# A change to a kernel

A Trainium2 kernel in raw Bass. Each change is traced through the code before it is run; then its result is given, and at the end why.

## The inputs

From the reference program:

~~~python
kernel_name = 'mk_flamingo_gated_d1_seqx_r8_1472a2'
~~~

The reference program's inputs, by name, type and shape:

~~~text
x: float32 [4, 256, 256]
ctx_2048: float32 [4, 1601, 256]
g_xattn: float32 [1]
g_ffn: float32 [1]
L0_xattn_Wq: float32 [256, 256]
L0_xattn_bq: float32 [256]
L0_xattn_Wkv: float32 [256, 512]
L0_xattn_bkv: float32 [512]
L0_xattn_Wp: float32 [256, 256]
L0_xattn_bp: float32 [256]
L0_ffn_router_w: float32 [64, 256]
L0_ffn_gate_up_proj: float32 [64, 128, 256]
L0_ffn_down_proj: float32 [64, 256, 64]
L0_ffn_shared_gate_w: float32 [64, 256]
L0_ffn_shared_up_w: float32 [64, 256]
L0_ffn_shared_down_w: float32 [256, 64]
L0_ffn_shared_expert_gate_w: float32 [1, 256]
~~~

## The kernel

This version passes the check below. Parts that the changes do not touch are left out, as marked.

~~~python
from contextlib import ExitStack
import concourse.bass as bass
from concourse import mybir
F32 = mybir.dt.float32
F32R = mybir.dt.float32r
BF16 = mybir.dt.bfloat16
U8 = mybir.dt.uint8
U32 = mybir.dt.uint32
ALU = mybir.AluOpType
ACT = mybir.ActivationFunctionType
AX = mybir.AxisListType
P = 128
D = 256
KD = D // P
H = 16
HD = D // H
NQ = 1024
QT = NQ // P
NK = 6404
KC = 512
NKC = NK // KC
TAIL = NK - NKC * KC
TAILW = TAIL // 4
VT = 4 * (NKC + 1)
PARTS = 3
QR = PARTS * HD
HP = 64
SC = 1024
SCS = [(a, min(SC, NK - a)) for a in range(0, NK, SC)]
NSC = len(SCS)
UNITS = H * QT
STEPS = UNITS // 2
WG = 4
E = 64
I = 64
EG = 4
NEG = E // EG
TOPK = 8
RW = E + 2
ROUND = 1.5 * 2.0 ** 23
LN255 = 5.541263545158426
LN_EPS = 1e-5
QMIN = 1e-8
def last_axis(ap, n):
    return ap.unsqueeze(len(ap.shape)).broadcast_to(list(ap.shape) + [n])
def middle_axis(ap, n):
    return ap.unsqueeze(1).broadcast_to([ap.shape[0], n, ap.shape[1]])
def product(nc, out, stationary, moving, start, stop, **kw):
    (a_hi, a_lo), (b_hi, b_lo) = stationary, moving
    nc.tensor.matmul(out, a_hi, b_hi, start=start, stop=False, **kw)
    nc.tensor.matmul(out, a_hi, b_lo, start=False, stop=False, **kw)
    return nc.tensor.matmul(out, a_lo, b_hi, start=False, stop=stop, **kw)
class Steps:
    def __init__(self, engine, sem, base=0):
        self.engine, self.sem, self.n, self.base = engine, sem, 0, base
    def then(self, instruction):
        instruction.then_inc(self.sem, 1)
        self.n += 1
        self.engine.wait_ge(self.sem, self.base + self.n)
LN_STEPS = 8
BEFORE_LN = 3
VAR_STEP = 3
# ... lines 63 to 83 left out
def projections(nc, io, keep, scratch):
    x, ident, sv, sq, v, kT, qT, heads_in = (keep[n] for n in ("x", "ident", "sv", "sq", "v", "kT", "qT", "heads_in"))
    kT_d, qT_d = scratch
    with ExitStack() as ctx:
        def sb(name, shape, dt=F32):
            return ctx.enter_context(nc.sbuf_tensor(name, shape, dt))
        def psum(name, shape, dt=F32):
            return ctx.enter_context(nc.psum_tensor(name, shape, dt))
        def sem(name):
            return ctx.enter_context(nc.semaphore(name))
        NC = NKC + 1
        ITEMS = NC + 2
        VP = 4 * KC
        VPS = [(a, min(VP, NK - a)) for a in range(0, NK, VP)]
# ... lines 98 to 134 left out
        ctx_in = [sem("ctx_in0"), sem("ctx_in1")]
        consts = sem("consts")
        qsteps = sem("qsteps")
        root = sem("root")
# ... lines 139 to 165 left out
        LK = 5
        ctx_view = io["ctxT"].rearrange("(k p) n -> p k n", p=P)
        @block.sync
        def _(sp):
            def load(c, par, width):
                sp.dma_start(ctxc[:, par, :, 0:width],
                             ctx_view[:, :, bass.ds(c * KC, width)]).then_inc(ctx_in[par], 16)
            def store(n, par, dram, at, width):
                sp.wait_ge(turned_taken, n + 1)
                for half in range(2):
                    dst = dram.rearrange("(g two) r n -> two r g n", two=2)[half]
                    sp.dma_start(dst[:, :, bass.ds(at, width)],
                                 turned[HP * half:HP * half + QR, par, :, 0:width]).then_inc(stored[par], 16)
            sp.dma_start(x[:, :, :], io["x"].rearrange("(t p) d -> p t d", p=P)).then_inc(loaded, 16)
            sp.dma_start(wkv[:, :, :], io["Wkv"].rearrange("(k p) n -> p k n", p=P)).then_inc(w_loaded, 16)
            load(0, 0, KC)
            sp.dma_start(ident[:, :], io["eye"]).then_inc(loaded, 16)
            sp.dma_start(bk[:, :], io["bkv"][:, 0:D].broadcast_to([P, D])).then_inc(w_loaded, 16)
            sp.dma_start(bv[:, :], io["bv"]).then_inc(w_loaded, 16)
            sp.dma_start(wq[:, :, :], io["Wq"].rearrange("(k p) n -> p k n", p=P)).then_inc(wq_loaded, 16)
            load(1, 1, KC)
            sp.dma_start(bq[:, :], io["bq"].broadcast_to([P, D])).then_inc(loaded, 16)
            for c in range(2):
                sp.wait_ge(v_ready, c + 1)
                load(c + 2, c, KC)
            for c in range(2):
                store(c, c, kT_d, c * KC, KC)
            for n in range(2, 4):
                store(n, n % 2, qT_d, (n - 2) * KC, KC)
                sp.wait_ge(v_ready, n + 1)
                load(n + 2, n % 2, KC)
            with sp.Fori(2, NKC // 2 - 1) as i:
                for par in range(2):
                    n = 2 * i + par
                    store(n, par, kT_d, (n - 2) * KC, KC)
                    sp.wait_ge(v_ready, n + 1)
                    load(n + 2, par, KC)
            store(NKC - 2, 0, kT_d, (NKC - 4) * KC, KC)
            sp.wait_ge(v_ready, NKC - 1)
            load(NKC, 0, TAIL)
            for n in range(NKC - 1, ITEMS):
                store(n, n % 2, kT_d, (n - 2) * KC, KC if n < ITEMS - 1 else TAIL)
            sp.wait_ge(stored[0], 32 * (NKC // 2 + 2))
            sp.wait_ge(stored[1], 32 * (NKC // 2 + 1))
            sp.wait_ge(consts, 3)
            for head in range(2):
                sp.dma_start(kT[0:QR, head, :], kT_d[head]).then_inc(heads_in[head], 16)
                sp.dma_start(qT[0:QR, head, :], qT_d[head, :, 0:2 * P]).then_inc(heads_in[head], 16)
        @block.gpsimd
        def _(pool):
            pool.memset(parts[:, :, :, :, :].rearrange("p a b h n -> p (a b h n)").bitcast(U32), 0).then_inc(consts, 1)
            pool.memset(kT[:, :, :].rearrange("p a n -> p (a n)").bitcast(U32), 0).then_inc(consts, 1)
            pool.memset(qT[:, :, :].rearrange("p a n -> p (a n)").bitcast(U32), 0).then_inc(consts, 1)
            def residuals(c, par):
                pool.wait_ge(hi_done, c + 1)
                if not (isinstance(c, int) and c == 0):
                    pool.wait_ge(kparts, c)
                pool.tensor_tensor(kres[:, :, :].rearrange("p i (h e) -> p i h e", h=H),
                                   kq[:, par].rearrange("p i (h e) -> p i h e", h=H),
                                   parts[:, par, :, :, 0:HD], ALU.subtract).then_inc(res_done, 1)
                pool.wait_ge(mid_done, c + 1)
                pool.tensor_tensor(parts[:, par, :, :, 2 * HD:3 * HD],
                                   kres[:, :, :].rearrange("p i (h e) -> p i h e", h=H),
                                   parts[:, par, :, :, HD:2 * HD], ALU.subtract).then_inc(kparts, 1)
            residuals(0, 0)
            residuals(1, 1)
            with pool.Fori(1, NKC // 2) as i:
                for par in range(2):
                    residuals(2 * i + par, par)
            residuals(NKC, 0)
            for n, (a, w) in enumerate(VPS):
                pool.wait_ge(v_shifted, n + 1)
                if n >= 2:
                    pool.wait_ge(v_turned, 4 * (n - 1))
                pool.tensor_scalar(vint[n % 2][:, 1, 0:w], vT[:, 1, a:a + w], -ROUND, 1.0,
                                   ALU.add, ALU.mult).then_inc(v_rounded2, 1)
        @block.scalar
        def _(act):
            act.wait_ge(qsteps, VAR_STEP)
            nc.scalar.activation(ln[:, 1, :], ln[:, 0, :], ACT.Sqrt).then_inc(root, 1)
            for k in range(KD):
                act.wait_ge(hT_turned, k + 1)
                nc.scalar.copy(hT[:, k, :], ptf[:, k * NQ:(k + 1) * NQ]).then_inc(hT_ready, 1)
            def chunk(c, par, width=KC):
                act.wait_ge(kq_ready, c + 1)
                if not (isinstance(c, int) and c < 2):
                    act.wait_ge(turned_ready, c + 1)
                nc.scalar.copy(parts[:, par, :, :, 0:HD],
                               kq[:, par].rearrange("p i (h e) -> p i h e", h=H)).then_inc(hi_done, 1)
                act.wait_ge(v_ready, c + 1)
                for k in range(KD):
                    done = nc.scalar.activation(vT[:, k, bass.ds(c * KC, width)], pv[:, k, 0:width], ACT.Identity,
                                                bias=bv[:, k:k + 1])
                done.then_inc(v_taken, 1)
                act.wait_ge(res_done, c + 1)
                nc.scalar.copy(parts[:, par, :, :, HD:2 * HD],
                               kres[:, :, :].rearrange("p i (h e) -> p i h e", h=H)).then_inc(mid_done, 1)
            def evacuate_item(n, par, uses):
                act.wait_ge(turned_ready, n + 1)
                if not (isinstance(uses, int) and uses == 0):
                    act.wait_ge(stored[par], 32 * uses)
                nc.scalar.copy(turned[:, par, :, :], pt[:, :, :]).then_inc(turned_taken, 1)
            act.wait_ge(w_loaded, 48)
            act.wait_ge(consts, 1)
            chunk(0, 0)
            chunk(1, 1)
            for n in range(3):
                evacuate_item(n, n % 2, n // 2)
            with act.Fori(1, NKC // 2) as i:
                chunk(2 * i, 0)
                evacuate_item(2 * i + 1, 1, i)
                chunk(2 * i + 1, 1)
                evacuate_item(2 * i + 2, 0, i + 1)
            chunk(NKC, 0, TAIL)
            evacuate_item(NKC + 1, 1, NKC // 2)
            evacuate_item(NKC + 2, 0, NKC // 2 + 1)
            for t in range(NC):
                m = min(P, NK // 4 - t * P)
                act.wait_ge(v_turned, t + 1)
                nc.scalar.copy(v[0:m, :, 4 * t:4 * t + 4, :].rearrange("p h b e -> p b h e"),
                               pt[0:m, 2 * (t % 4):2 * (t % 4) + 2, :]
                               .rearrange("p a (b h e) -> p (a b) h e", b=2, h=H)).then_inc(v_kept, 1)
        @block.tensor
        def _(pe):
            def project_k(c, par, width, loads):
                pe.wait_ge(ctx_in[par], 16 * loads)
                if not (isinstance(c, int) and c == 0):
                    pe.wait_ge(k_taken, c)
                for i in range(-(-width // P)):
                    m = min(P, width - i * P)
                    for k in range(KD):
                        mm = nc.tensor.matmul(pk[0:m, i, :], ctxc[:, par, k, i * P:i * P + m], wkv[:, k, 0:D],
                                              start=(k == 0), stop=(k == KD - 1))
                mm.then_inc(k_ready, 1)
            def project_v(c, par, width):
                if not (isinstance(c, int) and c == 0):
                    pe.wait_ge(v_taken, c)
                for n in range(KD):
                    for k in range(KD):
                        mm = nc.tensor.matmul(pv[:, n, 0:width], wkv[:, k, D + n * P:D + (n + 1) * P],
                                              ctxc[:, par, k, 0:width], start=(k == 0), stop=(k == KD - 1))
                mm.then_inc(v_ready, 1)
            def turn(n, par):
                if isinstance(n, int) and n == 0:
                    pe.wait_ge(q_taken, 1)
                else:
                    pe.wait_ge(turned_taken, n)
                if isinstance(n, int) and n < 4:
                    pe.wait_ge(kparts if n < 2 else qparts, n % 2 + 1)
                else:
                    pe.wait_ge(kparts, n - 1)
                for i in range(4):
                    for g in range(H // 2):
                        mm = nc.tensor.transpose(
                            pt[:, g, i * P:(i + 1) * P],
                            parts[:, par, i, 2 * g:2 * g + 2, :].rearrange("p a b -> p (a b)"), identb[:, :])
                mm.then_inc(turned_ready, 1)
            pe.wait_ge(w_loaded, 48)
            project_k(0, 0, KC, 1)
            project_v(0, 0, KC)
            pe.wait_ge(h_ready, 1)
            for k in range(KD):
                for t in range(QT):
                    mm = nc.tensor.transpose(ptf[:, k * NQ + t * P:k * NQ + (t + 1) * P],
                                             h[:, t, k * P:(k + 1) * P], ident[:, :])
                mm.then_inc(hT_turned, 1)
            project_k(1, 1, KC, 1)
            pe.wait_ge(hT_ready, KD)
            pe.wait_ge(wq_loaded, 16)
            for t in range(QT):
                for k in range(KD):
                    mm = nc.tensor.matmul(ptf[:, t * D:(t + 1) * D], hT[:, k, t * P:(t + 1) * P], wq[:, k, :],
                                          start=(k == 0), stop=(k == KD - 1))
            mm.then_inc(q_ready, 1)
            project_v(1, 1, KC)
            turn(0, 0)
# ... lines 342 to 357 left out
            for t in range(NC):
# ... lines 359 to 365 left out
                for b in range(4):
                    for k in range(KD):
                        a = (t % 4) * 4 * P + b
                        mm = nc.tensor.transpose(pt[0:m, 2 * (t % 4) + b // 2, (b % 2) * D + k * P:][:, 0:P],
                                                 vint[n % 2][:, k, a:a + 4 * m - 3:4], identb[:, :])
                mm.then_inc(v_turned, 1)
        @block.vector
        def _(dve):
# ... lines 374 to 377 left out
            def heads(t):
                return t.rearrange("p i (h e) -> p (i h) e", e=HD)
            def quantise(c, par):
                k = Steps(dve, ksteps, LK * c)
# ... lines 382 to 388 left out
                k.then(nc.vector.reciprocal(kinv[:, :], kscale[:, :]))
                k.then(nc.vector.tensor_tensor(heads(kr[:, :, :]), heads(kf[:, :, :]), last_axis(kinv[:, :], HD),
                                               ALU.mult))
                k.then(nc.vector.tensor_scalar(kr[:, :, :], kr[:, :, :], ROUND, ROUND, ALU.add, ALU.subtract))
                if not (isinstance(c, int) and c < 2):
                    dve.wait_ge(res_done, c - 1)
                nc.vector.tensor_tensor(heads(kq[:, par]), heads(kr[:, :, :]), last_axis(kscale[:, :], HD),
                                        ALU.mult).then_inc(kq_ready, 1)
            def v_maxima(c, width=KC):
                dve.wait_ge(v_taken, c + 1)
                nc.vector.tensor_reduce(vm[:, :, bass.ds(c, 1)].rearrange("p k o -> p (k o)"),
                                        vT[:, :, bass.ds(c * KC, width)], AX.X, ALU.max,
                                        apply_absolute_value=True).then_inc(v_max, 1)
            dve.wait_ge(w_loaded, 48)
# ... lines 403 to 411 left out
            nc.vector.tensor_scalar(sq[:, :, :].rearrange("p (g h) j -> p g h j", h=H),
                                    qscale[:, :].rearrange("p (g j h) -> p g h j", g=QT // 2, j=2),
                                    0.25, None, ALU.mult)
            q.then(nc.vector.tensor_tensor(heads(h), heads(h), last_axis(qinv[:, :], HD), ALU.mult))
            for r in range(2):
                dve.wait_ge(turned_ready, r + 1)
                for part in range(PARTS):
                    done = nc.vector.tensor_scalar(
                        parts[:, r, :, :, part * HD:(part + 1) * HD].rearrange("p i h e -> p (i h) e"),
                        heads(h[:, 4 * r:4 * r + 4, :]), ROUND, ROUND, ALU.add, ALU.subtract)
                done.then_inc(qparts, 1)
            v_maxima(0)
            with dve.Fori(1, NKC // 2) as i:
                for par in range(2):
                    quantise(2 * i + par, par)
                    v_maxima(2 * i + par - 1)
            quantise(NKC, 0)
            v_maxima(NKC - 1)
            v_maxima(NKC, TAIL)
            s = Steps(dve, vsteps)
            dve.wait_ge(v_max, NC)
            s.then(nc.vector.tensor_reduce(vcol[:, :], vm[:, :, :], AX.X, ALU.max))
            s.then(nc.vector.tensor_scalar(sv[:, :], vcol[:, :], 1.0 / 127.0, QMIN, ALU.mult, ALU.max))
            s.then(nc.vector.reciprocal(vinv[:, :], sv[:, :]))
            for n, (a, w) in enumerate(VPS):
                for k in (1, 0):
                    done = nc.vector.tensor_scalar(vT[:, k, a:a + w], vT[:, k, a:a + w], vinv[:, k:k + 1], ROUND,
                                                   ALU.mult, ALU.add)
                done.then_inc(v_shifted, 1)
                dve.wait_ge(v_shifted, n + 1)
                if n >= 2:
                    dve.wait_ge(v_turned, 4 * (n - 1))
                nc.vector.tensor_scalar(vint[n % 2][:, 0, 0:w], vT[:, 0, a:a + w], ROUND, None,
                                        ALU.subtract).then_inc(v_rounded, 1)
def attention(nc, keep, scratch):
    ident, sq, o, sums, v, kT, qT, heads_in = (keep[n] for n in ("ident", "sq", "o", "sums", "v", "kT", "qT", "heads_in"))
    kT_d, qT_d = scratch
    LOOP = 8
    LAG_T, LAG_PV = 2, 3
    with ExitStack() as ctx:
        def sb(name, shape, dt=F32):
            return ctx.enter_context(nc.sbuf_tensor(name, shape, dt))
        def psum(name, shape, dt=F32):
            return ctx.enter_context(nc.psum_tensor(name, shape, dt))
        def sem(name):
            return ctx.enter_context(nc.semaphore(name))
        s = sb("s", [P, 2, NK])
        e8 = sb("e8", [P, 2, NK], U8)
        words = sb("words", [P, 2, NKC + 1, P], U32)
        pT = sb("pT", [P, 2, VT, P], BF16)
        smax = sb("smax", [P, 2, NSC])
        nmax = sb("nmax", [P, 2])
        bias = sb("bias", [P, 2])
        ps = psum("ps", [P, 2, SC])
        pw = psum("pw", [P, 3, KC])
        po = psum("po", [P, KC])
        scored = sem("scored")
        copied = sem("copied")
        max_ready = sem("max_ready")
        bias_ready = sem("bias_ready")
        exped = sem("exped")
        turned = sem("turned")
        wordsd = sem("wordsd")
        unpacked = sem("unpacked")
        weighed = sem("weighed")
        o_taken = sem("o_taken")
        pool_passed = sem("pool_passed")
        sqf = sq[:, :, :].rearrange("p s j -> p (s j)")
        block = ctx.enter_context(nc.Block())
        def first(n):
            return isinstance(n, int) and n < 2
        @block.sync
        def _(sp):
            def load_heads(st, par, head, group):
                if not first(st):
                    sp.wait_ge(scored, 2 * NSC * (st - 1))
                sp.dma_start(kT[0:QR, par, :],
                             kT_d[bass.ds(head, 1)].rearrange("o r n -> (o r) n")).then_inc(heads_in[par], 16)
                sp.dma_start(qT[0:QR, par, :],
                             qT_d[bass.ds(head, 1), :, bass.ds(group * 2 * P, 2 * P)]
                             .rearrange("o r n -> (o r) n")).then_inc(heads_in[par], 16)
            load_heads(2, 0, 2, 0)
            load_heads(3, 1, 3, 0)
            with sp.Fori(2, STEPS // 2) as i:
                group, hp = i // (H // 2), i % (H // 2)
                load_heads(2 * i, 0, 2 * hp, group)
                load_heads(2 * i + 1, 1, 2 * hp + 1, group)
            for par in range(2):
                sp.wait_ge(heads_in[par], 32 * (STEPS // 2))
        @block.tensor
        def _(pe):
            def scores(u, par, j, early, c):
                a, w = SCS[c]
                n = NSC * u + c
                if not (early and u == 0 and c < 2):
                    pe.wait_ge(copied, n - 1)
                if c == 1 and not (early and u < LAG_T + 1):
                    pe.wait_ge(wordsd, WG * (u - LAG_T))
                for b in range(a, a + w, KC):
                    m = min(KC, a + w - b)
                    mm = nc.tensor.matmul(ps[:, buffer(j, c), b - a:b - a + m], qT[:, par, j * P:(j + 1) * P],
                                          kT[:, par, b:b + m], start=True, stop=True)
                mm.then_inc(scored, 1)
            def buffer(j, c):
                return (NSC * j + c) % 2
            def turn(w_, j, g, early):
                if g == 0:
                    pe.wait_ge(exped, w_ + 1)
                if g < WG - 1:
                    if not early:
                        pe.wait_ge(wordsd, WG * (w_ - 1) + g + 1)
                    out = pw[:, g, :]
                else:
                    out = ps[:, buffer(j, NSC - 1), KC:2 * KC]
                ew = e8[:, j, :].bitcast(F32)
                for t in range(4 * g, min(4 * g + 4, NKC + 1)):
                    m = min(P, NK // 4 - t * P)
                    mm = nc.tensor.transpose(out[0:m, (t % 4) * P:(t % 4 + 1) * P], ew[:, t * P:t * P + m],
                                             ident[:, :])
                mm.then_inc(turned, 1)
            def weigh(w_, k, head, g, early):
                j = k % 2
                if g == 0:
                    if not (early and w_ == 0):
                        pe.wait_ge(o_taken, w_)
                pe.wait_ge(unpacked, WG * w_ + g + 1)
                for t in range(16 * g, min(16 * g + 16, VT)):
                    m = min(P, NK // 4 - (t // 4) * P)
                    mm = nc.tensor.matmul(po[:, 0:HD], pT[0:m, j, t, :],
                                          v[0:m, bass.ds(head, 1), t, :].rearrange("p o e -> p (o e)"),
                                          start=(t == 0), stop=(t == VT - 1))
                if g == WG - 1:
                    mm.then_inc(weighed, 1)
            def unit(i, k, early=False):
                u, par, j = 4 * i + k, k // 2, k % 2
                turns = not early or u >= LAG_T
                weighs = not early or u >= LAG_PV
                kv = (k - LAG_PV) % 4
                head = (u - LAG_PV) // 2 % H
                if j == 0:
                    pe.wait_ge(heads_in[par], 32 * (i + 1))
                for c in range(NSC):
                    scores(u, par, j, early, c)
                    if turns and c < WG - 1:
                        turn(u - LAG_T, j, c, early and u == LAG_T)
                    if turns and c == NSC - 1:
                        turn(u - LAG_T, j, WG - 1, early)
                    if weighs and 3 <= c <= 5:
                        weigh(u - LAG_PV, kv, head, c - 3, early)
                    if weighs and c == 5:
                        weigh(u - LAG_PV, kv, head, WG - 1, early)
            for k in range(4):
                unit(0, k, True)
            with pe.Fori(1, UNITS // 4) as i:
                for k in range(4):
                    unit(i, k)
            pe.wait_ge(copied, NSC * UNITS)
            for u in range(UNITS, UNITS + LAG_PV):
                if u < UNITS + LAG_T:
                    for g in range(WG):
                        if g == WG - 1 and u > UNITS:
                            pe.wait_ge(wordsd, WG * (u - LAG_T))
                        turn(u - LAG_T, u % 2, g, False)
                w_ = u - LAG_PV
                for g in range(WG):
                    weigh(w_, w_ % 4, w_ // 2 % H, g, False)
        @block.scalar
        def _(act):
            def exp(u, j, early):
                act.wait_ge(bias_ready, u + 1)
                if not early:
                    act.wait_ge(turned, WG * (u - 1))
                nc.scalar.activation(e8[:, j, :], s[:, j, :], ACT.Exp, bias=bias[:, j:j + 1],
                                     scale=sqf[:, bass.ds(u, 1)], accum_out=sums[:, bass.ds(u, 1)]).then_inc(exped, 1)
            def take_words(w_, j, early):
                if not early:
                    act.wait_ge(unpacked, WG * (w_ - 1))
                for g in range(WG):
                    act.wait_ge(turned, WG * w_ + g + 1)
                    if g < WG - 1:
                        nc.scalar.copy(words[:, j, 4 * g:4 * g + 4, :].rearrange("p t q -> p (t q)"),
                                       pw[:, g, :].bitcast(U32)).then_inc(wordsd, 1)
                    else:
                        nc.scalar.copy(words[0:TAILW, j, NKC, :],
                                       ps[0:TAILW, (NSC * j + NSC - 1) % 2, KC:KC + P].bitcast(U32)).then_inc(wordsd, 1)
            exp(0, 0, True)
            exp(1, 1, True)
            take_words(0, 0, True)
            exp(2, 0, False)
            take_words(1, 1, True)
            exp(3, 1, False)
            for u in range(4, LOOP):
                take_words(u - 2, u % 2, False)
                exp(u, u % 2, False)
            with act.Fori(1, UNITS // LOOP) as i:
                for k in range(LOOP):
                    take_words(LOOP * i + k - 2, k % 2, False)
                    exp(LOOP * i + k, k % 2, False)
            for j in range(2):
                take_words(UNITS - 2 + j, j, False)
        @block.gpsimd
        def _(pool):
            def unpack(w_, j, early):
                if not early:
                    pool.wait_ge(weighed, w_ - 1)
                for g in range(WG):
                    pool.wait_ge(wordsd, WG * w_ + g + 1)
                    pool.sem_inc(pool_passed, 1)
                    m, a, b = (P, 4 * g, 4 * g + 4) if g < WG - 1 else (TAILW, NKC, NKC + 1)
                    nc.gpsimd.tensor_scalar(
                        pT[0:m, j, 4 * a:4 * b, :].rearrange("p (t b) q -> p t b q", b=4),
                        words[0:m, j, a:b, :].bitcast(U8).rearrange("p t (q b) -> p t b q", b=4),
                        1.0, 0.0, ALU.mult, ALU.add).then_inc(unpacked, 1)
            for w_ in range(LOOP):
                unpack(w_, w_ % 2, w_ < 2)
            with pool.Fori(1, UNITS // LOOP) as i:
                for k in range(LOOP):
                    unpack(LOOP * i + k, k % 2, False)
        @block.vector
        def _(dve):
            def take_o(w_):
                dve.wait_ge(weighed, w_ + 1)
                nc.vector.tensor_copy(o[:, bass.ds(w_ * HD, HD)], po[:, 0:HD]).then_inc(o_taken, 1)
            def unit(u, j, early):
                if not (early and u < 2):
                    dve.wait_ge(exped, u - 1)
                for c, (a, w) in enumerate(SCS):
                    dve.wait_ge(scored, NSC * u + c + 1)
                    nc.vector.tensor_scalar(s[:, j, a:a + w], ps[:, (NSC * j + c) % 2, 0:w], 1.0, None,
                                            ALU.mult, ALU.max, accum_out=smax[:, j, c:c + 1]).then_inc(copied, 1)
                dve.wait_ge(copied, NSC * (u + 1))
                nc.vector.tensor_reduce(nmax[:, j:j + 1], smax[:, j, :], AX.X, ALU.max, negate=True).then_inc(max_ready, 1)
                if not (early and u < LAG_PV):
                    take_o(u - LAG_PV)
                dve.wait_ge(max_ready, u + 1)
                nc.vector.tensor_scalar(bias[:, j:j + 1], nmax[:, j:j + 1], sqf[:, bass.ds(u, 1)], LN255,
                                        ALU.mult, ALU.add).then_inc(bias_ready, 1)
            for u in range(LOOP):
                unit(u, u % 2, True)
            with dve.Fori(1, UNITS // LOOP) as i:
                for k in range(LOOP):
                    unit(LOOP * i + k, k % 2, False)
            for w_ in range(UNITS - LAG_PV, UNITS):
                take_o(w_)
def ffn(nc, io, keep):
    x, ident, sv, o, sums = keep["x"], keep["ident"], keep["sv"], keep["o"], keep["sums"]
    with ExitStack() as ctx:
        def sb(name, shape, dt=F32):
            return ctx.enter_context(nc.sbuf_tensor(name, shape, dt))
        def psum(name, shape, dt=F32):
            return ctx.enter_context(nc.psum_tensor(name, shape, dt))
        def sem(name):
            return ctx.enter_context(nc.semaphore(name))
# ... lines 665 to 688 left out
        PIECE, WP = 2 * EG * I, KD + 1
# ... lines 690 to 734 left out
        NU = (NEG + 1) * QT
        LAG_T, LAG_D = 2, 3
        SPLIT_AT = (3, 4, 5)
        @block.sync
        def _(sp):
            for dst, src in ((wp[:, :, :], io["Wp"].rearrange("(k p) n -> p k n", p=P)),
                             (bp[:, :], io["bp"].broadcast_to([P, D])),
                             (gates[:, 0:1], io["g_xattn"].broadcast_to([P, 1])),
                             (gates[:, 1:2], io["g_ffn"].broadcast_to([P, 1])),
                             (router[:, :, :], io["router"].rearrange("(k p) n -> p k n", p=P))):
                sp.dma_start(dst, src).then_inc(loaded, 16)
            def load(g, par):
                sp.dma_start(weights[:, par, 0:KD, :], io["gate_up"][bass.ds(g, 1)].rearrange("o (k p) n -> p (o k) n", p=P))\
                  .then_inc(w_in[par], 16)
                sp.dma_start(weights[:, par, KD, :].rearrange("p (k n) -> p k n", k=2),
                             io["down"][bass.ds(g, 1)].rearrange("o (k p) n -> p (o k) n", p=P)).then_inc(w_in[par], 16)
            load(0, 0)
            load(1, 1)
            with sp.Fori(1, NEG // 2) as i:
                for par in range(2):
                    g = 2 * i + par
                    sp.wait_ge(w_split, WP * (g - 1))
                    load(g, par)
            sp.wait_ge(w_split, WP * (NEG - 1))
            sp.dma_start(weights[:, 0, 0:KD, 0:2 * I],
                         io["shared_gate_up"].rearrange("(k p) n -> p k n", p=P)).then_inc(w_in[0], 16)
            sp.dma_start(weights[0:I, 0, KD, 0:D], io["shared_down"]).then_inc(w_in[0], 16)
            out = io["out"].rearrange("(t p) d -> p t d", p=P)
            for half in range(2):
                sp.wait_ge(y_ready, half + 1)
                sp.dma_start(out[:, 4 * half:4 * half + 4, :], y[:, 4 * half:4 * half + 4, :]).then_inc(out_done, 16)
            sp.wait_ge(out_done, 32)
        @block.tensor
        def _(pe):
            def turn_rows(src):
                for k in range(KD):
                    for t in range(QT):
                        mm = nc.tensor.transpose(wide[:, k * NQ + t * P:k * NQ + (t + 1) * P],
                                                 src[:, t, k * P:(k + 1) * P], ident[:, :])
                    mm.then_inc(turned, 1)
            pe.wait_ge(loaded, 16 * 5)
            pe.wait_ge(o_ready, 1)
# ... lines 777 to 779 left out
            for t in range(QT):
                for k in range(KD):
                    mm = nc.tensor.matmul(pacc[:, t, :], xT[:, k, t * P:(t + 1) * P], wps[:, k, :],
                                          start=(k == 0), stop=(k == KD - 1))
            mm.then_inc(proj, 1)
            pe.wait_ge(h_ready, 1)
            turn_rows(on)
            pe.wait_ge(hT_ready, KD)
            pe.wait_ge(router_split, 2)
            for t in range(QT):
                for k in range(KD):
                    mm = product(nc, pat[:, t // 4, (t % 4) * P:(t % 4) * P + RW],
                                 [h[:, k, t * P:(t + 1) * P] for h in (hT_hi, hT_lo)],
                                 [r[:, k, :] for r in (router_hi, router_lo)], start=(k == 0), stop=(k == KD - 1))
            mm.then_inc(routed, 1)
            def gate_up(n, g, g_par, t, early, width=2 * EG * I):
                if t == 0:
                    pe.wait_ge(w_split, WP * g + KD)
                if not (early and n < 2):
                    pe.wait_ge(gu_done, n - 1)
                for k in range(KD):
                    mm = product(nc, pgu[:, t % 2, 0:width], [h[:, k, t * P:(t + 1) * P] for h in (hT_hi, hT_lo)],
                                 [w[:, g_par, k, 0:width] for w in (weights_hi, weights_lo)],
                                 start=(k == 0), stop=(k == KD - 1))
                mm.then_inc(gu_ready, 1)
            def turn(n, b, early, width=EG * I):
                pe.wait_ge(a_ready, n + 1)
                if not (early and n < 2):
                    pe.wait_ge(aT_ready, n - 1)
                for k in range(-(-width // P)):
                    m = min(P, width - k * P)
                    mm = nc.tensor.transpose(pat[0:m, b, k * P:(k + 1) * P], act_in[:, b, k * P:k * P + m], ident[:, :])
                mm.then_inc(a_turned, 1)
            def add(n, b, g, t, g_par, width=EG * I):
                if t == 0:
                    pe.wait_ge(w_split, WP * (g + 1))
                pe.wait_ge(aT_ready, n + 1)
                for k in range(-(-width // P)):
                    m = min(P, width - k * P)
                    mm = product(nc, pacc[:, t, :], [a[0:m, b, k * P:(k + 1) * P] for a in (aT_hi, aT_lo)],
                                 [w[0:m, g_par, KD, k * D:(k + 1) * D] for w in (weights_hi, weights_lo)],
                                 start=False, stop=False, skip_group_check=True)
                mm.then_inc(added, 1)
            def group(base, g, g_par, early, last=False):
                for t in range(QT):
                    n = base + t
                    gate_up(n, g, g_par, t, early, 2 * I if last else 2 * EG * I)
                    if not (early and n < LAG_T):
                        turn(n - LAG_T, t % 2, early, I if last and t >= LAG_T else EG * I)
                    if not (early and n < LAG_D):
                        same = t >= LAG_D
                        add(n - LAG_D, (t - LAG_D) % 2, g if same else g - 1, (t - LAG_D) % QT,
                            g_par if same else 1 - g_par, I if last and same else EG * I)
            pe.wait_ge(share_ready, 1)
            group(0, 0, 0, True)
# ... lines 835 to 845 left out
        def _(act):
# ... lines 847 to 850 left out
            def split_weights(g, par, piece):
                if piece == 0:
                    act.wait_ge(w_in[par], 32 * (g // 2 + 1))
                    if not (isinstance(g, int) and g < 2):
                        act.wait_ge(gu_ready, QT * (g - 1))
                if piece == KD and not (isinstance(g, int) and g < 2):
                    act.wait_ge(added, QT * (g - 1))
                nc.scalar.copy(weights_hi[:, par, piece, :], weights[:, par, piece, :]).then_inc(w_hi, 1)
# ... lines 859 to 873 left out
            def tanh(n, b, early, width=EG * I):
                act.wait_ge(gu_ready, n + 1)
                if not (early and n < 2):
                    act.wait_ge(gl_ready, n - 1)
                nc.scalar.activation(th[:, b, 0:width], pgu[:, b, 0:width], ACT.Tanh, scale=0.5).then_inc(th_ready, 1)
            def take(n, b, early, width=EG * I):
                act.wait_ge(a_turned, n + 1)
                if not (early and n < 2):
                    act.wait_ge(added, n - 1)
                m, w = (P, width) if width > P else (width, P)
                nc.scalar.copy(aT_hi[0:m, b, 0:w], pat[0:m, b, 0:w]).then_inc(aT_high, 1)
            def unit(n, g, par, t):
                tanh(n, t % 2, False)
                take(n - 2, t % 2, False)
                if t in SPLIT_AT:
                    split_weights(g + 1, 1 - par, SPLIT_AT.index(t))
# ... lines 890 to 903 left out
            for n in range(NEG * QT, NU + 2):
                if n < NU:
                    tanh(n, n % 2, False, I)
                take(n - 2, n % 2, False, I if n - 2 >= NEG * QT else EG * I)
        @block.gpsimd
        def _(pool):
            def weigh(n, b, t, col, early, experts=EG):
                pool.wait_ge(gu_done, n + 1)
                if not (early and n < 2):
                    pool.wait_ge(a_turned, n - 1)
                w = experts * I
                nc.gpsimd.tensor_tensor(act_in[:, b, 0:w].rearrange("p (e i) -> p e i", e=experts),
                                        gu[:, b, 0:w].rearrange("p (e i) -> p e i", e=experts),
                                        last_axis(share[:, t, bass.ds(col, experts)], I), ALU.mult).then_inc(a_ready, 1)
            def rest_of(par, piece, g):
                pool.wait_ge(w_hi, WP * g + piece + 1)
                nc.gpsimd.tensor_tensor(weights_lo[:, par, piece, :], weights[:, par, piece, :],
                                        weights_hi[:, par, piece, :].bitcast(F32), ALU.subtract).then_inc(w_split, 1)
            def group(g, par, early=False):
                for t in range(QT):
                    weigh(QT * g + t, t % 2, t, EG * g, early)
                    if t in SPLIT_AT and not early:
                        rest_of(1 - par, SPLIT_AT.index(t), g + 1)
            for g in range(2):
                for piece in range(WP):
                    rest_of(g, piece, g)
            pool.wait_ge(share_ready, 1)
            group(0, 0, True)
            group(1, 1)
            with pool.Fori(1, NEG // 2) as i:
                for par in range(2):
                    group(2 * i + par, par)
            for t in range(QT):
                weigh(NEG * QT + t, t % 2, t, E, False, 1)
        @block.vector
        def _(dve):
# ... lines 940 to 942 left out
            rs = rsum[:, :].rearrange("p (g h j) -> p g j h", h=H, j=2)
            ov = o[:, :].rearrange("p (g h j d) -> p g j h d", h=H, j=2, d=HD)
            for t in range(QT):
                done = nc.vector.tensor_tensor(on[:, t, :].rearrange("p (h d) -> p h d", h=H), ov[:, t // 2, t % 2],
                                               last_axis(rs[:, t // 2, t % 2], HD), ALU.mult)
            done.then_inc(o_ready, 1)
            dve.wait_ge(proj, 1)
# ... lines 950 to 985 left out
            def times(n, b, early, width=EG * I):
                dve.wait_ge(th_ready, n + 1)
                if not (early and n < 1):
                    dve.wait_ge(gu_done, n)
                nc.vector.scalar_tensor_tensor(gl[:, b, 0:width], th[:, b, 0:width], 1.0, pgu[:, b, 0:width],
                                               ALU.add, ALU.mult).then_inc(gl_ready, 1)
                dve.wait_ge(gl_ready, n + 1)
                if not (early and n < 2):
                    dve.wait_ge(a_ready, n - 1)
                nc.vector.tensor_tensor(gu[:, b, 0:width], gl[:, b, 0:width], pgu[:, b, width:2 * width],
                                        ALU.mult).then_inc(gu_done, 1)
            def rest_of(n, b, early, width=EG * I):
                dve.wait_ge(aT_high, n + 1)
                if not (early and n < 2):
                    dve.wait_ge(added, n - 1)
                m, w = (P, width) if width > P else (width, P)
                nc.vector.tensor_tensor(aT_lo[0:m, b, 0:w], pat[0:m, b, 0:w], aT_hi[0:m, b, 0:w].bitcast(F32),
                                        ALU.subtract).then_inc(aT_ready, 1)
# ... lines 1004 to 1011 left out
            for n in range(NEG * QT, NU + 2):
                if n < NU:
                    times(n, n % 2, False, I)
                rest_of(n - 2, n % 2, False, I if n - 2 >= NEG * QT else EG * I)
            dve.wait_ge(added, NU)
            for half in range(2):
# ... lines 1018 to 1020 left out
def program(nc, io):
    with ExitStack() as ctx:
        def sb(name, shape, dt=F32):
            return ctx.enter_context(nc.sbuf_tensor(name, shape, dt))
        keep = {
            "x": sb("x", [P, QT, D]),
            "ident": sb("ident", [P, P]),
            "sq": sb("sq", [P, STEPS, 2]),
            "sv": sb("sv", [P, KD]),
            "v": sb("v", [P, H, VT, HD], BF16),
            "kT": sb("kT", [P, 2, NK], BF16),
            "qT": sb("qT", [P, 2, 2 * P], BF16),
            "heads_in": [ctx.enter_context(nc.semaphore(f"heads_in{j}")) for j in range(2)],
            "o": sb("o", [P, UNITS * HD]),
            "sums": sb("sums", [P, UNITS]),
        }
        scratch = (nc.dram_tensor("kT_parts", (H, QR, NK), BF16, kind="Internal").ap(),
                   nc.dram_tensor("qT_parts", (H, QR, NQ), BF16, kind="Internal").ap())
# ... lines 1039 to 1041 left out
def kernel(**inputs):
# ... lines 1043 to 1065 left out
    for name, a in arrays.items():
        feed[f"in_{name}"] = np.ascontiguousarray(a)
        io[name] = nc.dram_tensor(f"in_{name}", a.shape, mybir.dt.from_np(a.dtype), kind="ExternalInput").ap()
    io["out"] = nc.dram_tensor("out_x", (NQ, D), F32, kind="ExternalOutput").ap()
# ... lines 1070 to 1073 left out
~~~

## The check

Each version is built for the chip and then run in the instruction-level simulator with its race detector on. The run must end, and the outputs must be finite and agree with the reference within bounds. A version can fail by a data race, a semaphore race, a deadlock, NaN or inf, wrong values, a read of memory that it has not written, or a refusal by the build. The simulator fills memory that was never written with NaN and refuses most reads of bytes that still belong to an earlier tile.

## Change 1, to the kernel above

~~~diff
--- before.py
+++ after.py
@@ -207,13 +207,14 @@
                 store(n, n % 2, kT_d, (n - 2) * KC, KC if n < ITEMS - 1 else TAIL)
             sp.wait_ge(stored[0], 32 * (NKC // 2 + 2))
             sp.wait_ge(stored[1], 32 * (NKC // 2 + 1))
-            sp.wait_ge(consts, 3)
+            sp.wait_ge(consts, 4)
             for head in range(2):
                 sp.dma_start(kT[0:QR, head, :], kT_d[head]).then_inc(heads_in[head], 16)
                 sp.dma_start(qT[0:QR, head, :], qT_d[head, :, 0:2 * P]).then_inc(heads_in[head], 16)
         @block.gpsimd
         def _(pool):
             pool.memset(parts[:, :, :, :, :].rearrange("p a b h n -> p (a b h n)").bitcast(U32), 0).then_inc(consts, 1)
+            pool.memset(v[:, :, VT - 4:VT, :], 0.0).then_inc(consts, 1)
             pool.memset(kT[:, :, :].rearrange("p a n -> p (a n)").bitcast(U32), 0).then_inc(consts, 1)
             pool.memset(qT[:, :, :].rearrange("p a n -> p (a n)").bitcast(U32), 0).then_inc(consts, 1)
             def residuals(c, par):
@@ -266,7 +267,7 @@
                     act.wait_ge(stored[par], 32 * uses)
                 nc.scalar.copy(turned[:, par, :, :], pt[:, :, :]).then_inc(turned_taken, 1)
             act.wait_ge(w_loaded, 48)
-            act.wait_ge(consts, 1)
+            act.wait_ge(consts, 2)
             chunk(0, 0)
             chunk(1, 1)
             for n in range(3):
@@ -455,6 +456,7 @@
             return ctx.enter_context(nc.psum_tensor(name, shape, dt))
         def sem(name):
             return ctx.enter_context(nc.semaphore(name))
+        vh = sb("vh", [P, 2, VT, HD], BF16)
         s = sb("s", [P, 2, NK])
         e8 = sb("e8", [P, 2, NK], U8)
         words = sb("words", [P, 2, NKC + 1, P], U32)
@@ -465,6 +467,7 @@
         ps = psum("ps", [P, 2, SC])
         pw = psum("pw", [P, 3, KC])
         po = psum("po", [P, KC])
+        v_in = [sem("v_in0"), sem("v_in1")]
         scored = sem("scored")
         copied = sem("copied")
         max_ready = sem("max_ready")
@@ -490,14 +493,26 @@
                 sp.dma_start(qT[0:QR, par, :],
                              qT_d[bass.ds(head, 1), :, bass.ds(group * 2 * P, 2 * P)]
                              .rearrange("o r n -> (o r) n")).then_inc(heads_in[par], 16)
+            def load_v(st, par, head):
+                if not first(st):
+                    sp.wait_ge(weighed, 2 * (st - 1))
+                sp.dma_start(vh[:, par].rearrange("p t d -> p (t d)"),
+                             v[:, bass.ds(head, 1)].rearrange("p o t d -> p (o t d)")).then_inc(v_in[par], 16)
+            load_v(0, 0, 0)
             load_heads(2, 0, 2, 0)
+            load_v(1, 1, 1)
             load_heads(3, 1, 3, 0)
+            load_v(2, 0, 2)
             with sp.Fori(2, STEPS // 2) as i:
                 group, hp = i // (H // 2), i % (H // 2)
                 load_heads(2 * i, 0, 2 * hp, group)
+                load_v(2 * i - 1, 1, (2 * hp + H - 1) % H)
                 load_heads(2 * i + 1, 1, 2 * hp + 1, group)
+                load_v(2 * i, 0, 2 * hp)
+            load_v(STEPS - 1, 1, H - 1)
             for par in range(2):
                 sp.wait_ge(heads_in[par], 32 * (STEPS // 2))
+                sp.wait_ge(v_in[par], 16 * (STEPS // 2))
         @block.tensor
         def _(pe):
             def scores(u, par, j, early, c):
@@ -529,16 +544,16 @@
                     mm = nc.tensor.transpose(out[0:m, (t % 4) * P:(t % 4 + 1) * P], ew[:, t * P:t * P + m],
                                              ident[:, :])
                 mm.then_inc(turned, 1)
-            def weigh(w_, k, head, g, early):
-                j = k % 2
+            def weigh(w_, k, loads, g, early):
+                par, j = k // 2, k % 2
                 if g == 0:
+                    pe.wait_ge(v_in[par], 16 * loads)
                     if not (early and w_ == 0):
                         pe.wait_ge(o_taken, w_)
                 pe.wait_ge(unpacked, WG * w_ + g + 1)
                 for t in range(16 * g, min(16 * g + 16, VT)):
                     m = min(P, NK // 4 - (t // 4) * P)
-                    mm = nc.tensor.matmul(po[:, 0:HD], pT[0:m, j, t, :],
-                                          v[0:m, bass.ds(head, 1), t, :].rearrange("p o e -> p (o e)"),
+                    mm = nc.tensor.matmul(po[:, 0:HD], pT[0:m, j, t, :], vh[0:m, par, t, :],
                                           start=(t == 0), stop=(t == VT - 1))
                 if g == WG - 1:
                     mm.then_inc(weighed, 1)
@@ -547,7 +562,7 @@
                 turns = not early or u >= LAG_T
                 weighs = not early or u >= LAG_PV
                 kv = (k - LAG_PV) % 4
-                head = (u - LAG_PV) // 2 % H
+                loads = i + 1 if k >= LAG_PV else i
                 if j == 0:
                     pe.wait_ge(heads_in[par], 32 * (i + 1))
                 for c in range(NSC):
@@ -557,9 +572,9 @@
                     if turns and c == NSC - 1:
                         turn(u - LAG_T, j, WG - 1, early)
                     if weighs and 3 <= c <= 5:
-                        weigh(u - LAG_PV, kv, head, c - 3, early)
+                        weigh(u - LAG_PV, kv, loads, c - 3, early)
                     if weighs and c == 5:
-                        weigh(u - LAG_PV, kv, head, WG - 1, early)
+                        weigh(u - LAG_PV, kv, loads, WG - 1, early)
             for k in range(4):
                 unit(0, k, True)
             with pe.Fori(1, UNITS // 4) as i:
@@ -574,7 +589,7 @@
                         turn(u - LAG_T, u % 2, g, False)
                 w_ = u - LAG_PV
                 for g in range(WG):
-                    weigh(w_, w_ % 4, w_ // 2 % H, g, False)
+                    weigh(w_, w_ % 4, w_ // 4 + 1, g, False)
         @block.scalar
         def _(act):
             def exp(u, j, early):
~~~

### Trace

1. The hunks, in order.
- SP in `projections`: `consts` wait 3 → 4 before the loads into `kT`, `qT`.
- Pool: new `memset(v[:, :, VT - 4:VT, :], 0.0)`, second in the queue, +1 on `consts`.
- ACT: `consts` wait 1 → 2.
- New SBUF tensor `vh` [128, 2, 52, 16] bf16.
- New semaphores `v_in0`, `v_in1`.
- SP in `attention`: `load_v` copies one head of `v` into `vh[:, par]`, waits on `weighed`, +16 on `v_in[par]`; final waits on `v_in`.
- PE `weigh`: waits `v_in[par] >= 16 * loads`, reads `vh[0:m, par, t, :]` in place of `v`.
- PE `unit`: `head` replaced by `loads`, passed to both `weigh` calls.
- PE epilogue: `w_ // 4 + 1` passed as `loads`.

2. Constants: NKC = 6404 // 512 = 12, NC = 13, VT = 52, UNITS = 128, STEPS = 64, NSC = 7.

3. Are all bytes of `v` written before `load_v` reads 128 partitions? ACT writes `v[0:m, :, 4 * t:4 * t + 4, :]` with m = min(128, 1601 − 128t). For t = 0..11 that is 128; for t = 12 it is 65. Partitions 65..127 of tiles 48..51 have no ACT writer, and the memset over `VT - 4:VT` = 48:52 fills them with zero.

4. Memset against ACT's copy into `v[0:65, :, 48:52]`: `act.wait_ge(consts, 2)` stands before that copy. The Trainium skill, page "GPSIMD Engine Reference", says an instruction completes only when all eight cores are done and that each core goes on to the next instruction after its own share. The second increment therefore covers `parts` and `v` on every core. SP's value 4 needs all four memsets. Only Pool increments `consts` in the printed lines. The memset is an SBUF write on GpSimd, bf16, partitions in dim 0, with runs of 64 elements.

5. ACT's writes of `v` (`v_kept`) against SP's read in the next block: no printed wait in `attention` names `v_kept`. The boundary between the blocks is in the left-out lines of `program`, and lines of `projections` are also left out, so this is not decided by the printed lines. The same boundary carries `sq`, written by DVE and read by ACT in `exp`.

6. The load sequence on SP. Step st serves units 2st and 2st+1, with par = st % 2 and head = st % 16.
- Prologue: steps 0, 1, 2 with heads 0, 1, 2.
- i = 2: hp = 2; step 3 gets (4 + 15) % 16 = 3, step 4 gets 4.
- i = 8: hp = 0; step 15 gets 15, step 16 gets 0.
- i = 31: hp = 7; step 61 gets 29 % 16 = 13, step 62 gets 14. Then step 63 gets 15.
Each equals the old `w_ // 2 % H`. Par 0 gets steps 0, 2, …, 62 and par 1 gets 1, 3, …, 63: 32 loads each, 512 = `16 * (STEPS // 2)`.

7. PE's `loads` and `par`. Unit w_ belongs to step w_ // 2, which is load number w_ // 4 + 1 on parity (w_ % 4) // 2.
- i = 0, k = 3: w_ = 0, kv = 0, par 0, loads 1.
- i = 1, k = 0: w_ = 1, kv = 1, par 0, loads 1. k = 1, 2: w_ = 2, 3, par 1, loads 1. k = 3: w_ = 4, par 0, loads 2.
- i = 16, k = 1: w_ = 62, kv = 2, par 1, loads 16 = 62 // 4 + 1.
- i = 31, k = 3: w_ = 124, par 0, loads 32.
- Epilogue: w_ = 125 (par 0), 126, 127 (par 1), loads 32.
All match, and the wait sits at g == 0, the first group issued for a unit.

8. Overwrite of `vh[:, par]` while PE reads it? `load_v(st)` replaces step st−2, whose units are 2st−4 and 2st−3. Both are weighed when `weighed` = 2st−2, and the line is `sp.wait_ge(weighed, 2 * (st - 1))`. For st = 2 that is 2 (units 0, 1); for st = 63 it is 124 (through unit 123, step 61). The increment hangs on the last matmul, g = 3, t = 51. The Trainium skill, page "TensorE: Matmul & The Clock Gate", says matmuls start and end in program order, so that one increment covers the earlier reads. `first(st)` skips the wait only for the integers 0 and 1; in the loop st is an expression and the wait is emitted.

9. Can two DMAs be in flight on one `v_in[par]`? The Trainium skill, page "DMA: Bandwidth & Descriptors", warns that a shared semaphore can then reach its count early. Load st+2 waits for `weighed >= 2st + 2`, which needs unit 2st+1 weighed, and that follows PE's `v_in` wait for load st. One load per parity is in flight, so the value 16·loads has one possible meaning.

10. Does the interleaving on SP close a cycle? The order is heads(s), v(s−1), heads(s+1), v(s).
- v(s−1) waits `weighed >= 2s − 4`, unit 2s−5, weighed inside unit u = 2s−2. That unit needs heads(s−1) and v(s−3), both issued earlier.
- heads(s+1) waits `scored >= 14s`, the end of unit 2s−1. That unit weighs 2s−4, needing v(s−2), issued before heads(s).
- Prologue: v(0); heads(2) needs `scored >= 14` (units 0, 1, no weighing, heads 0 from `projections`); v(1); heads(3) needs 28 (unit 3 weighs unit 0, v(0) issued); v(2) needs `weighed >= 2`, unit 1 weighed in u = 4, needing heads(2) and v(0).
- heads(4) needs 42, the end of unit 5, which weighs unit 2 with v(1). v(3) needs `weighed >= 4`, in u = 6, with heads(3).
- End: v(63) needs 124, unit 123 in u = 126, with heads(63) and v(61) issued in i = 31.
Every wait depends only on DMAs earlier in SP's order; in `attention` the ACT, DVE and Pool waits are unchanged and none of them names a DMA semaphore.

11. Operands. The DMA is SBUF → SBUF, bf16 to bf16 with no cast, so SP may issue it. Each partition moves one contiguous run of 52·16·2 = 1664 bytes. `bass.ds(head, 1)` offsets along the free dimension, at most 15·1664 bytes, ending at 26624, the row length. Dim 0 stays the partition. How the builder lowers a register offset on an SBUF source the Trainium skill does not say. The matmul reads `vh[0:m, par, t, :]`, shape [m, 16], a static pattern starting at partition 0 like `pT[0:m]`.

12. Space in `attention`, bytes per partition. Kept: x 8192, ident 512, sq 512, sv 8, v 26624, kT 25616, qT 1024, o 8192, sums 512 = 71192. Local: s 51232, e8 12808, words 13312, pT 26624, smax/nmax/bias 72 = 104048. With `vh` at 3328 the sum is 178568, far under about 208 KiB. PSUM is untouched. Two semaphores are added.

13. Weighing. No fault follows from the printed lines: heads, parities and counts agree, the unwritten corner of `v` is zeroed, and no wait cycle forms. The riskiest new access is the DMA overwrite of `vh[:, par]` against PE's reads, closed by `sp.wait_ge(weighed, 2 * (st - 1))`, with `pe.wait_ge(v_in[par], 16 * loads)` closing the other direction. The open points are the block boundary of step 5 and the register offset of step 11. The forecast is a pass.

Verdict before the run: it passes the check (chance of passing: 85 in 100).

### Result

The version passed the check.

## Why change 1 passed

A near version read memory that it had not written, or went out of bounds:

~~~text
RuntimeError: Attempt to read data for sbuf tensor v (id: 10) accessed memory that's partially uninitialized
~~~

From that version to this one:

~~~diff
--- before.py
+++ after.py
@@ -208,5 +208,5 @@
             sp.wait_ge(stored[0], 32 * (NKC // 2 + 2))
             sp.wait_ge(stored[1], 32 * (NKC // 2 + 1))
-            sp.wait_ge(consts, 3)
+            sp.wait_ge(consts, 4)
             for head in range(2):
                 sp.dma_start(kT[0:QR, head, :], kT_d[head]).then_inc(heads_in[head], 16)
@@ -215,4 +215,5 @@
         def _(pool):
             pool.memset(parts[:, :, :, :, :].rearrange("p a b h n -> p (a b h n)").bitcast(U32), 0).then_inc(consts, 1)
+            pool.memset(v[:, :, VT - 4:VT, :], 0.0).then_inc(consts, 1)
             pool.memset(kT[:, :, :].rearrange("p a n -> p (a n)").bitcast(U32), 0).then_inc(consts, 1)
             pool.memset(qT[:, :, :].rearrange("p a n -> p (a n)").bitcast(U32), 0).then_inc(consts, 1)
@@ -267,5 +268,5 @@
                 nc.scalar.copy(turned[:, par, :, :], pt[:, :, :]).then_inc(turned_taken, 1)
             act.wait_ge(w_loaded, 48)
-            act.wait_ge(consts, 1)
+            act.wait_ge(consts, 2)
             chunk(0, 0)
             chunk(1, 1)
~~~

The weakest place is `load_v`, which reads all 128 partitions of one head of `v`. Before the change the printed reader of `v` was the matmul on `v[0:m, bass.ds(head, 1), t, :]`, and that `0:m` slice kept it inside written rows. ACT fills `v[0:m, :, 4 * t:4 * t + 4, :]` with `m = min(P, NK // 4 - t * P)`; at t = 12 that is 1601 − 1536 = 65, so partitions 65..127 of tiles 48..51 have no ACT writer.

The rule comes from the check and the message: a DMA's read of SBUF bytes never written is refused, even though the matmul later uses only `vh[0:m, par, t, :]`. The line `pool.memset(v[:, :, VT - 4:VT, :], 0.0)` fills tiles 48..51 on all partitions. The near version lacks it and stopped with "sbuf tensor v ... partially uninitialized"; the message names no instruction, but the kernel before the change passed without this memset, and `load_v` is the only reader of `v` that the change adds.

`act.wait_ge(consts, 2)` puts the memset before ACT's copy into rows 0..64, and `sp.wait_ge(consts, 4)` keeps the `kT`, `qT` loads behind all four memsets. Reuse of `vh[:, par]` is held by `sp.wait_ge(weighed, 2 * (st - 1))` and `pe.wait_ge(v_in[par], 16 * loads)`. On a chip, not run, the near version's unwritten rows would likely land in `vh` and go unread.

The trace in hindsight. Step 3 decided it: m = 65 at t = 12 leaves partitions 65..127 of tiles 48..51 without an ACT writer, and the memset covers them. Steps 4, 8 and 9 closed the ordering.

Step 5 rested on left-out lines (`program`, parts of `projections`) and said so; the pass shows the race detector reported no race between ACT's writes of `v` and `load_v`. Step 11's doubt about the register offset `bass.ds(head, 1)` on an SBUF source is settled for the build and the simulator, not for the chip. Step 13 ranked the overwrite of `vh` as the riskiest access, while the near version broke at the read that step 3 had closed.

To carry over. When a change replaces a read sliced to `0:m` partitions by a DMA over the whole tile, check which partitions the last, partial tile's writer leaves unwritten. A memset added to fill them shifts the counts of the semaphore it shares, so recount every wait on that semaphore.
